# A change to a kernel

A Trainium2 kernel in raw Bass. Each change is traced through the code before it is run; then its result is given, and at the end why.

## The inputs

From the reference program:

~~~python
kernel_name = 'mk_decoder_postln_d1_seqx_r8_b22e7a'
~~~

The reference program's inputs, by name, type and shape:

~~~text
x: float32 [8, 256, 128]
ctx_1024: float32 [8, 64, 128]
mask_1x1xSxS2_fk1: float32 [1, 1, 256, 64]
L0_attn_Wq: float32 [128, 128]
L0_attn_bq: float32 [128]
L0_attn_Wk: float32 [128, 128]
L0_attn_bk: float32 [128]
L0_attn_Wv: float32 [128, 128]
L0_attn_bv: float32 [128]
L0_xattn_wq_w: float32 [128, 128]
L0_xattn_wq_b: float32 [128]
L0_xattn_wk_w: float32 [128, 128]
L0_xattn_wk_b: float32 [128]
L0_xattn_wv_w: float32 [128, 128]
L0_xattn_wv_b: float32 [128]
L0_xattn_dense_w: float32 [128, 128]
L0_xattn_dense_b: float32 [128]
L0_ffn_W1: float32 [128, 512]
L0_ffn_b1: float32 [512]
L0_ffn_W2: float32 [512, 128]
L0_ffn_b2: float32 [128]
~~~

## The kernel

This version passes the check below. Parts that the changes do not touch are left out, as marked.

~~~python
from contextlib import ExitStack
import concourse.bass as bass
from concourse import mybir
F32 = mybir.dt.float32
F32R = mybir.dt.float32r
ALU = mybir.AluOpType
ACT = mybir.ActivationFunctionType
AX = mybir.AxisListType
P = 128
B, S, D = 8, 256, 128
SC = 64
H, HD = 16, 8
FF = 512
QT = S // P
QUADS, HQ = 4, 4
PAIRS = H // 2
FC = FF // P
STRIP = 32
QROWS = HQ * HD
NROWS = 3 * QROWS
MROWS = 2 * HQ
EPS = 1e-5
MASK_SCALE = -1e9
KSCALE = HD ** -0.5
FIRST = [("ident", P), ("wq", D), ("wk", D), ("bq", 1), ("bk", 1)]
SECOND = [("cos", 2 * S), ("sin", 2 * S), ("head_of_row", HQ), ("wv", D), ("bv", D)]
LATER = [("wqx", D), ("wkx", D), ("wvx", D), ("dense", D), ("w1", FF), ("w2", FC * D), ("bqx", 1), ("bkx", 1),
         ("b1", FC), ("bvx", D), ("dense_b", D), ("b2", D), ("mask", S), ("key_of_row", 8 * SC)]
def columns(fields):
    at, n = {}, 0
    for name, width in fields:
        at[name] = (n, width)
        n += width
    return at, n
FIRST_AT, FIRST_N = columns(FIRST)
SECOND_AT, SECOND_N = columns(SECOND)
LATER_AT, LATER_N = columns(LATER)
def build(nc, x_d, ctx_d, first_d, second_d, later_d, out_d):
    with ExitStack() as ctx:
        def sb(name, shape):
            return ctx.enter_context(nc.sbuf_tensor(name, shape, F32))
        def psum(name, shape):
            return ctx.enter_context(nc.psum_tensor(name, shape, F32))
        def sem(name):
            return ctx.enter_context(nc.semaphore(name))
        def sems(name, n):
            return [sem(f"{name}{j}") for j in range(n)]
        qx_scratch = nc.dram_tensor("qx_scratch", [P, 2, S], F32, kind="Internal").ap()
        kx_scratch = nc.dram_tensor("kx_scratch", [P, 2, SC], F32, kind="Internal").ap()
# ... lines 50 to 52 left out
        def const(name):
            for array, at in ((first, FIRST_AT), (second, SECOND_AT), (later, LATER_AT)):
                if name in at:
                    return array[:, at[name][0]:at[name][0] + at[name][1]]
            raise KeyError(name)
        x_in = sb("x_in", [P, QT, D])
        x_res = sb("x_res", [P, QT, D])
# ... lines 60 to 74 left out
        ctxvT = sb("ctxvT", [P, QUADS, S])
        recip1 = sb("recip1", [P, QT * H])
        att1 = sb("att1", [P, QT, D])
        sum1 = sb("sum1", [P, QT, D])
        x1 = sb("x1", [P, QT, D])
        x1_bias = sb("x1_bias", [P, QT, D])
        x1T = sb("x1T", [P, S])
        qx = sb("qx", [P, S])
        qx_parts = sb("qx_parts", [P, 2, S])
        qx_slots = sb("qx_slots", [P, QUADS, S])
        ctxT2 = sb("ctxT2", [P, 2 * SC])
        kx = sb("kx", [P, SC])
        kx_parts = sb("kx_parts", [P, 2, SC])
# ... lines 88 to 116 left out
        prep_ps = psum("prep_ps", [P, 512])
        tail_ps = psum("tail_ps", [P, 2, 512])
# ... lines 119 to 121 left out
        x_loaded, xres_loaded, ctx_loaded = sem("x_loaded"), sem("xres_loaded"), sem("ctx_loaded")
# ... lines 123 to 135 left out
        pv_copied = sems("pv_copied", 2)
        pvT_made = sem("pvT_made")
        recip1_done, att1_done, sum1_done = sem("recip1_done"), sem("att1_done"), sem("sum1_done")
        stats_done, aggr_done, var_done, rstd_done = (sems(n, 3) for n in ("stats_done", "aggr_done", "var_done", "rstd_done"))
        x1_done, x1b_done, x1T_made, x1T_copied = sem("x1_done"), sem("x1b_done"), sem("x1T_made"), sem("x1T_copied")
        qx_made, qx_copied, qx_hi_done, qx_lo_done = sem("qx_made"), sem("qx_copied"), sem("qx_hi_done"), sem("qx_lo_done")
        qx_out, qx_slots_in = sem("qx_out"), sem("qx_slots_in")
        ctxT_made, ctxT_copied = sem("ctxT_made"), sem("ctxT_copied")
        kx_made, vx_made, kx_copied, vx_copied = sem("kx_made"), sem("vx_made"), sem("kx_copied"), sem("vx_copied")
        kx_hi_done, kx_lo_done, kx_out, kx_slots_in = sem("kx_hi_done"), sem("kx_lo_done"), sem("kx_out"), sem("kx_slots_in")
        kx_diag_done = sem("kx_diag_done")
        maxx_ready, maxx_done = sems("maxx_ready", QT), sems("maxx_done", QT)
        maxx_hi_done, maxx_split, maxxT_made, maxxT_in = sem("maxx_hi_done"), sem("maxx_split"), sem("maxxT_made"), sem("maxxT_in")
# ... lines 149 to 151 left out
        dense_made, sum2_done, x2_done, x2b_done = sem("dense_made"), sem("sum2_done"), sem("x2_done"), sem("x2b_done")
        x2T_made, x2T_copied, h_made, h_copied = sem("x2T_made"), sem("x2T_copied"), sem("h_made"), sem("h_copied")
        ffn_made, sum3_done, y_done, stored = sem("ffn_made"), sem("sum3_done"), sem("y_done"), sem("stored")
        def fixed_wait(eng):
            eng.wait_ge(first_in, 16)
        FIRST_LOOPED, END_LOOPED = 3, B - 2
        class Counts:
            def __init__(self, at):
                self.w, self.n, self.s = at("w", 3, 1), at("n", 2, 1), at("s", 1, 1)
                self.m, self.t, self.u = at("m", 0, 1), at("t", -1, 1), at("u", -2, 1)
            def dma(self, at):
                self.w_16, self.w_32, self.n_32 = at("w16", 3, 16), at("w32", 3, 32), at("n32", 2, 32)
                self.n_48, self.s_48 = at("n48", 2, 48), at("s48", 1, 48)
                self.m_16, self.m_32, self.m_48 = at("m16", 0, 16), at("m32", 0, 32), at("m48", 0, 48)
                self.t_16, self.t_48, self.u_16 = at("t16", -1, 16), at("t48", -1, 48), at("u16", -2, 16)
                return self
        def peeled(e):
            number = lambda name, k, unit: min(max(0, e + k), B) * unit
            r = Counts(number).dma(number)
            r.e = e
            r.early, r.prep, r.self_ = e + 2 < B, 0 <= e + 1 < B, 0 <= e < B
            r.mid, r.tail, r.last = 0 <= e - 1 < B, 0 <= e - 2 < B, 0 <= e - 3 < B
            r.starts_early, r.starts_prep, r.starts_self, r.starts_mid = e == -2, e == -1, e == 0, e == 1
            return r
        def iterations(eng, name, body):
            for e in range(-2, FIRST_LOOPED):
                body(peeled(e))
            registers = []
            def register(role, k, unit):
                reg = eng.alloc_register(f"{name}_{role}_runs")
                eng.reg_mov(reg, (FIRST_LOOPED + k) * unit)
                registers.append((reg, unit))
                return reg
            r = Counts(register).dma(register)
            r.early = r.prep = r.self_ = r.mid = r.tail = r.last = True
            r.starts_early = r.starts_prep = r.starts_self = r.starts_mid = False
            with eng.Fori(FIRST_LOOPED, END_LOOPED) as e:
                r.e = e
                body(r)
                for reg, unit in registers:
                    eng.reg_add(reg, reg, unit)
            for e in range(END_LOOPED, B + 3):
                body(peeled(e))
# ... lines 195 to 198 left out
            def slot_loads(g, made, used):
                sp.wait_ge(qk_lo_done, made)
                if used:
                    sp.wait_ge(exp_ready[g][1], used)
                if used:
                    sp.wait_ge(diag_done[g], used)
                for s, (qp, kp) in enumerate(((0, 2), (0, 3), (1, 2))):
                    sp.dma_start(slots[QROWS * s:QROWS * (s + 1), g, :, :],
                                 qk_parts[QROWS * g:QROWS * (g + 1), qp:kp + 1:kp - qp, :]).then_inc(slots_in[g], 16)
            def body(r):
                if r.mid:
                    fixed_wait(sp)
                    if r.t:
                        sp.wait_ge(ctxT_made, r.t)
                    for j in range(2):
                        sp.dma_start(ctx_in[j * SC:(j + 1) * SC, :], ctx_d[r.e - 1]).then_inc(ctx_loaded, 16)
                    fixed_wait(sp)
                    if r.t:
                        sp.wait_ge(sum1_done, r.t)
                    sp.dma_start(x_res[:], x_d[r.e - 1].rearrange("(t p) d -> p t d", p=P)).then_inc(xres_loaded, 16)
                if r.early:
                    if r.n:
                        fixed_wait(sp)
                        sp.wait_ge(xT_made, r.n)
                    sp.dma_start(x_in[:], x_d[r.e + 2].rearrange("(t p) d -> p t d", p=P)).then_inc(x_loaded, 16)
                if r.starts_early:
                    sp.dma_start(second[:], second_d).then_inc(second_in, 16)
                    sp.dma_start(later[:], later_d).then_inc(later_in, 16)
                if r.self_:
                    slot_loads(3, r.s, r.m)
                if r.prep:
                    slot_loads(0, r.n, r.s)
                    slot_loads(1, r.n, r.s)
                if r.mid:
                    sp.wait_ge(kx_lo_done, r.m)
                    if r.t:
                        sp.wait_ge(kx_slots_in, r.t_48)
                    sp.dma_start(kx_scratch, kx_parts[:]).then_inc(kx_out, 16)
                    sp.wait_ge(kx_out, r.m_16)
                    if r.t:
                        sp.wait_ge(kx_diag_done, r.t)
                    for s, part in enumerate((0, 1, 0)):
                        sp.dma_start(kx_slots[QROWS * s:QROWS * (s + 1), :, :],
                                     kx_scratch[:, part, :].rearrange("(g r) c -> r g c", g=QUADS)).then_inc(kx_slots_in, 16)
                    sp.wait_ge(qx_lo_done, r.m)
                    if r.t:
                        sp.wait_ge(qx_slots_in, r.t_48)
                    sp.dma_start(qx_scratch, qx_parts[:]).then_inc(qx_out, 16)
                if r.prep:
                    slot_loads(2, r.n, r.s)
                if r.mid:
                    sp.wait_ge(qx_out, r.m_16)
                    if r.t:
                        sp.wait_ge(expx_ready[1], r.t)
                    for s, part in enumerate((0, 0, 1)):
                        sp.dma_start(qx_slots[QROWS * s:QROWS * (s + 1), :, :],
                                     qx_scratch[:, part, :].rearrange("(g r) c -> r g c", g=QUADS)).then_inc(qx_slots_in, 16)
                if r.early:
                    sp.wait_ge(qk_copied, r.w)
                    if r.n:
                        sp.wait_ge(rope_sin, r.n)
                    for half in range(2):
                        sp.dma_start(qk_swapped[half:P:2, :, :], qk[1 - half:P:2, :, :]).then_inc(qk_swap_in, 16)
                if r.last:
                    fixed_wait(sp)
                    sp.wait_ge(y_done, r.u)
                    sp.dma_start(out_d[r.e - 3].rearrange("(t p) d -> p t d", p=P), y[:]).then_inc(stored, 16)
# ... lines 266 to 268 left out
        def _(pe):
# ... lines 270 to 273 left out
            def max_scores(g, t, done, free, free_count):
                pe.wait_ge(diag_done[g], done)
                if free_count:
                    pe.wait_ge(free, free_count)
                for h in range(0, HQ, 2):
                    mm = pe.matmul(scores_qk[:, h * S:(h + 2) * S], sp_r[0:NROWS, g, 0, t * P:(t + 1) * P],
                                   kd_r[0:NROWS, g, h:h + 2, :], start=True, stop=True)
                mm.then_inc(max_ready[g][t], 1)
            def exp_scores(g, half, done, free, free_count):
                if half == 0:
                    pe.wait_ge(maxT_in[g], done)
                if free_count:
                    pe.wait_ge(free, free_count)
                for j in range(2):
                    for kt in range(QT):
                        mm = pe.matmul(scores_kq[:, (2 * j + kt) * S:(2 * j + kt + 1) * S],
                                       kd_r[:, g, 2 * half + j, kt * P:(kt + 1) * P], sp_r[:, g, 0, :],
                                       start=True, stop=True)
                mm.then_inc(exp_ready[g][half], 1)
            def max_transposes(g, done):
                pe.wait_ge(max_split[g], done)
                for t in range(QT):
                    mm = pe.transpose(prep_ps[0:MROWS, t * P:(t + 1) * P], max_parts[:, g, t, :], ident)
                mm.then_inc(maxT_made[g], 1)
            def pv(g, done, previous):
                pe.wait_ge(exp_done[g][0], done)
                pe.wait_ge(exp_done[g][1], done)
                if g == 0:
                    pe.wait_ge(v_placed, done)
                    if previous:
                        pe.wait_ge(pv_copied[1], previous)
                if g == 2:
                    pe.wait_ge(pv_copied[0], done)
                for kt in range(QT):
                    for h in range(HQ):
                        mm = pe.matmul(pv_acc[STRIP * h:STRIP * (h + 1), g % 2, :], v_ones[:, kt, HQ * g + h, :],
                                       probs[:, g % 2, h, kt, :], start=(kt == 0), stop=(kt == QT - 1),
                                       tile_position=(0, STRIP * h))
                mm.then_inc(pv_done[g], 1)
            def maxx_scores(t, r):
                if t == 0:
                    if r.t:
                        pe.wait_ge(kx_diag_done, r.t)
                    if r.t:
                        pe.wait_ge(qx_slots_in, r.t_48)
                    if r.self_:
                        pe.wait_ge(max_done[1][1], r.s)
                    else:
                        pe.wait_ge(max_done[3][1], B)
                        pe.wait_ge(maxx_done[1], r.u)
                else:
                    if r.t:
                        pe.wait_ge(maxx_done[0], r.t)
                for half in range(2):
                    pe.matmul(scores_qk[:, half * 512:(half + 1) * 512], mask_r[:, t * P:(t + 1) * P], keys_r,
                              start=True, stop=False, skip_group_check=True)
                    for g in range(2 * half, 2 * half + 2):
                        mm = pe.matmul(scores_qk[:, g * 256:(g + 1) * 256], qxs_r[0:NROWS, g, t * P:(t + 1) * P],
                                       kxd_r[0:NROWS, g, :, :], start=False, stop=True, skip_group_check=True)
                mm.then_inc(maxx_ready[t], 1)
            def expx_scores(u, r):
                if u == 0:
                    if r.t:
                        pe.wait_ge(maxxT_in, r.t)
                    if r.self_:
                        pe.wait_ge(exp_done[1][1], r.s)
                    else:
                        pe.wait_ge(exp_done[3][1], B)
                        pe.wait_ge(expx_done[1], r.u)
                else:
                    if r.t:
                        pe.wait_ge(expx_done[0], r.t)
                for p in range(4 * u, 4 * u + 4):
                    o = scores_kq[:, (p % 4) * S:(p % 4 + 1) * S]
                    pe.matmul(o, keys_r[:, 0:P], mask_r, start=True, stop=False)
                    mm = pe.matmul(o, kxd_r[:, p // 2, 2 * (p % 2):2 * (p % 2) + 2, :], qxs_r[:, p // 2, :],
                                   start=False, stop=True)
                mm.then_inc(expx_ready[u], 1)
            def body(r):
                if r.starts_self:
                    pe.wait_ge(mask_step, 1)
                if r.starts_mid:
# ... lines 356 to 373 left out
                if r.tail:
                    if r.self_:
                        pe.wait_ge(maxT_in[0], r.s)
                    else:
                        pe.wait_ge(maxT_in[3], B)
                        pe.wait_ge(kx_copied, r.t)
                    pe.matmul(prep_ps[:, P:2 * P], ctxT2[:], const("wvx"), start=True, stop=True).then_inc(vx_made, 1)
                if r.last:
                    pe.wait_ge(att2T_copied, r.u)
# ... lines 383 to 385 left out
                    mm.then_inc(dense_made, 1)
                if r.self_:
                    exp_scores(0, 0, r.s, exp_done[3][1], r.m)
                if r.tail:
                    maxx_scores(0, r)
                if r.mid:
                    pv(3, r.m, r.t)
                if r.self_:
                    if r.tail:
                        pe.wait_ge(vx_copied, r.t)
                    else:
                        pe.wait_ge(maxT_in[0], r.s)
                    max_transposes(1, r.s)
                    exp_scores(0, 1, r.s, exp_done[0][0], r.s)
                if r.tail:
                    maxx_scores(1, r)
                if r.mid:
                    pe.wait_ge(ctx_loaded, r.m_32)
                    if r.self_:
                        pe.wait_ge(maxT_in[1], r.s)
                    else:
                        pe.wait_ge(vx_copied, r.t)
                    pe.transpose(prep_ps[:, 0:P], ctx_in[:], ident).then_inc(ctxT_made, 1)
                    pe.wait_ge(pv_copied[1], r.m)
                    if r.u:
                        pe.wait_ge(sum2_done, r.u)
                    for t in range(QT):
                        for g in range(QUADS):
                            mm = pe.transpose(tail_ps[:, t, g * P:(g + 1) * P], ctxvT[:, g, t * P:(t + 1) * P], ident)
                    mm.then_inc(pvT_made, 1)
                if r.self_:
                    exp_scores(1, 0, r.s, exp_done[0][1], r.s)
                if r.self_:
                    if r.tail:
                        pe.wait_ge(maxx_done[1], r.t)
                    max_scores(2, 0, r.s, max_done[1][1], r.s)
                    pv(0, r.s, r.m)
                if r.last:
                    pe.wait_ge(x2_done, r.u)
                    if r.mid:
                        pe.wait_ge(att1_done, r.m)
                    for t in range(QT):
                        mm = pe.transpose(tail_ps[:, 0, t * P:(t + 1) * P], x2[:, t, :], ident)
                    mm.then_inc(x2T_made, 1)
                if r.tail:
                    pe.wait_ge(maxx_split, r.t)
                    if r.mid:
                        pe.wait_ge(ctxT_copied, r.m)
                    else:
                        pe.wait_ge(vx_copied, r.t)
# ... lines 436 to 442 left out
                    max_scores(2, 1, r.s, max_done[2][0], r.s)
                if r.last:
                    pe.wait_ge(x2T_copied, r.u)
                    for c in range(FC):
                        mm = pe.matmul(tail_ps[:, c // 2, (c % 2) * S:(c % 2 + 1) * S], const("w1")[:, c * P:(c + 1) * P],
                                       x2T[:], start=True, stop=True)
                    mm.then_inc(h_made, 1)
                if r.mid:
                    pe.wait_ge(ctxT_copied, r.m)
                    if r.tail:
                        pe.wait_ge(maxxT_in, r.t)
                    pe.matmul(prep_ps[:, 0:SC], const("wkx"), ctxT2[:, 0:SC], start=True, stop=True).then_inc(kx_made, 1)
                if r.tail:
                    expx_scores(0, r)
                if r.self_:
                    max_scores(3, 0, r.s, max_done[2][1], r.s)
                    pv(1, r.s, r.m)
                    if r.mid:
                        pe.wait_ge(kx_copied, r.m)
                    else:
                        pe.wait_ge(maxT_in[1], r.s)
                    max_transposes(2, r.s)
                if r.tail:
                    expx_scores(1, r)
                if r.self_:
                    max_scores(3, 1, r.s, max_done[3][0], r.s)
                if r.mid:
                    pe.wait_ge(x1_done, r.m)
                    if r.last:
                        pe.wait_ge(h_copied, r.u)
                    for t in range(QT):
                        mm = pe.transpose(tail_ps[:, 0, t * P:(t + 1) * P], x1[:, t, :], ident)
                    mm.then_inc(x1T_made, 1)
                if r.last:
                    pe.wait_ge(h_copied, r.u)
                    for t in range(QT):
                        for c in range(FC):
# ... lines 480 to 495 left out
                    exp_scores(2, 0, r.s, exp_done[1][1], r.s)
                if r.prep:
                    max_scores(0, 0, r.n, max_done[3][1], r.s)
                if r.mid:
                    pe.wait_ge(x1T_copied, r.m)
                    pe.matmul(tail_ps[:, 0, S:2 * S], const("wqx"), x1T[:], start=True, stop=True).then_inc(qx_made, 1)
                if r.self_:
                    if r.prep:
                        pe.wait_ge(v_copied, r.n)
# ... lines 505 to 508 left out
                if r.tail:
# ... lines 510 to 512 left out
                    if r.mid:
                        pe.wait_ge(qx_copied, r.m)
                    for p in range(PAIRS):
                        h = p % HQ
# ... lines 517 to 549 left out
        def _(act):
            def exp(g, half, done, previous):
                act.wait_ge(exp_ready[g][half], done)
                if half == 0:
                    used = done if g >= 2 else previous
                    if used:
                        act.wait_ge(pv_done[(g + 2) % QUADS], used)
                nc.scalar.activation(probs[:, g % 2, 2 * half:2 * half + 2, :, :], scores_kq[:], ACT.Exp
                                     ).then_inc(exp_done[g][half], 1)
            def maxT(g, done):
                act.wait_ge(maxT_made[g], done)
                nc.scalar.copy(slots[NROWS:NROWS + MROWS, g, 0, :].bitcast(F32R), prep_ps[0:MROWS, 0:S]
                               ).then_inc(maxT_in[g], 1)
            def pv_copy(half, done, previous):
                act.wait_ge(pv_done[2 * half + 1], done)
                if previous:
                    act.wait_ge(pvT_made, previous)
                nc.scalar.copy(ctxvT[:, 2 * half:2 * half + 2, :], pv_acc[:]).then_inc(pv_copied[half], 1)
            def body(r):
                if r.starts_mid:
                    act.wait_ge(later_in, 16)
                if r.self_:
                    maxT(0, r.s)
                if r.mid:
                    exp(3, 1, r.m, r.t)
                if r.last:
                    act.wait_ge(att2T_made, r.u)
                    nc.scalar.copy(att2T[:], tail_ps[:, 0, 0:S]).then_inc(att2T_copied, 1)
                if r.self_:
                    exp(0, 0, r.s, r.m)
# ... lines 580 to 584 left out
                if r.mid:
                    act.wait_ge(ctxT_made, r.m)
                    if r.t:
                        act.wait_ge(vx_made, r.t)
                    nc.scalar.copy(ctxT2[:], prep_ps[:, 0:P]).then_inc(ctxT_copied, 1)
                if r.self_:
                    exp(1, 0, r.s, r.m)
                if r.last:
                    act.wait_ge(x2T_made, r.u)
                    nc.scalar.copy(x2T[:], tail_ps[:, 0, 0:S]).then_inc(x2T_copied, 1)
                if r.tail:
                    act.wait_ge(maxxT_made, r.t)
                    for g in range(QUADS):
                        ins = nc.scalar.copy(qx_slots[NROWS:NROWS + MROWS, g, :].bitcast(F32R),
                                             prep_ps[STRIP * g:STRIP * g + MROWS, 0:S])
                    ins.then_inc(maxxT_in, 1)
                if r.self_:
                    exp(1, 1, r.s, r.m)
                if r.last:
                    act.wait_ge(h_made, r.u)
                    for c in range(FC):
                        ins = nc.scalar.activation(hT[:, c, :], tail_ps[:, c // 2, (c % 2) * S:(c % 2 + 1) * S],
                                                   ACT.Relu, bias=const("b1")[:, c:c + 1])
                    ins.then_inc(h_copied, 1)
                if r.tail:
                    act.wait_ge(expx_ready[0], r.t)
                    nc.scalar.activation(probsx[:, 0:4, :], scores_kq[:], ACT.Exp).then_inc(expx_done[0], 1)
                if r.self_:
                    pv_copy(0, r.s, r.m)
                    maxT(2, r.s)
                if r.tail:
                    act.wait_ge(expx_ready[1], r.t)
                    nc.scalar.activation(probsx[:, 4:8, :], scores_kq[:], ACT.Exp).then_inc(expx_done[1], 1)
                if r.mid:
                    act.wait_ge(x1T_made, r.m)
                    nc.scalar.copy(x1T[:], tail_ps[:, 0, 0:S]).then_inc(x1T_copied, 1)
                if r.self_:
                    exp(2, 0, r.s, r.m)
                if r.mid:
                    act.wait_ge(qx_made, r.m)
                    if r.t:
                        act.wait_ge(qx_lo_done, r.t)
                    nc.scalar.activation(qx[:], tail_ps[:, 0, S:2 * S], ACT.Identity, bias=const("bqx")).then_inc(qx_copied, 1)
                if r.self_:
                    maxT(3, r.s)
                    exp(2, 1, r.s, r.m)
                if r.tail:
                    act.wait_ge(pvx_done, r.t)
                    if r.u:
                        act.wait_ge(pvxT_made, r.u)
                    nc.scalar.copy(attvT[:], tail_ps[:, 0, :]).then_inc(pvx_copied, 1)
                if r.early:
                    act.wait_ge(xT_made, r.w)
                    if r.n:
                        act.wait_ge(v_made, r.n)
                    nc.scalar.copy(xT[:], prep_ps[:, 0:S]).then_inc(xT_copied, 1)
                if r.early:
                    act.wait_ge(qk_made, r.w)
                    if r.n:
                        act.wait_ge(rope_cos, r.n)
                        act.wait_ge(qk_swap_in, r.n_32)
                    nc.scalar.activation(qk[:, 0, :], prep_ps[:, 0:S], ACT.Identity, bias=const("bq"))
                    nc.scalar.activation(qk[:, 1, :], prep_ps[:, S:2 * S], ACT.Identity, bias=const("bk")).then_inc(qk_copied, 1)
# ... lines 648 to 653 left out
        def _(dve):
# ... lines 655 to 667 left out
            def reduce(g, t, done):
                dve.wait_ge(max_ready[g][t], done)
                nc.vector.tensor_reduce(neg_max[:, g, t, :], scores_qk[:].rearrange("p (h k) -> p h k", k=S), AX.X,
                                        ALU.max, negate=True).then_inc(max_done[g][t], 1)
            def split_max(g, done):
                dve.wait_ge(max_done[g][1], done)
                nc.vector.tensor_copy(max_parts[:, g, :, 0:HQ].bitcast(F32R), neg_max[:, g, :, :]).then_inc(max_hi_done[g], 1)
                dve.wait_ge(max_hi_done[g], done)
                nc.vector.tensor_tensor(max_parts[:, g, :, HQ:MROWS].bitcast(F32R), neg_max[:, g, :, :],
                                        max_parts[:, g, :, 0:HQ], ALU.subtract).then_inc(max_split[g], 1)
            def norm_stats(n, src, src_done, done):
                dve.wait_ge(src_done, done)
                for t in range(QT):
                    ins = nc.vector.bn_stats(stats[:, n, t, :], src[:, t, :])
                ins.then_inc(stats_done[n], 1)
                fixed_wait(dve)
                dve.wait_ge(stats_done[n], done)
                for t in range(QT):
                    ins = nc.vector.bn_aggr(mean_var[:, n, t, :], stats[:, n, t, :])
                ins.then_inc(aggr_done[n], 1)
                dve.wait_ge(aggr_done[n], done)
                nc.vector.tensor_scalar(var_eps[:, n, :], mean_var[:, n, :, 1], EPS, None, ALU.add).then_inc(var_done[n], 1)
            def normalize(n, src, out, out_done, done):
                dve.wait_ge(rstd_done[n], done)
                for t in range(QT):
                    ins = nc.vector.tensor_scalar(out[:, t, :], src[:, t, :], mean_var[:, n, t, 0:1], rstd[:, n, t:t + 1],
                                                  ALU.subtract, ALU.mult)
                ins.then_inc(out_done, 1)
            def body(r):
                if r.starts_prep:
                    dve.wait_ge(later_in, 16)
                    nc.vector.tensor_copy(key_of_row[:].bitcast(F32R), const("key_of_row"))
                    nc.vector.tensor_scalar(mask_neg[:], const("mask"), MASK_SCALE, None, ALU.mult).then_inc(mask_step, 1)
                    dve.wait_ge(mask_step, 2)
                    nc.vector.tensor_copy(mask_hi[:].bitcast(F32R), mask_neg[:])
                    nc.vector.tensor_copy(mask_parts[0:SC, :].bitcast(F32R), mask_neg[0:SC, :]).then_inc(mask_step, 1)
                    dve.wait_ge(mask_step, 3)
                    nc.vector.tensor_tensor(mask_parts[SC:P, :].bitcast(F32R), mask_neg[SC:P, :], mask_hi[SC:P, :], ALU.subtract
# ... lines 706 to 722 left out
                if r.last:
                    dve.wait_ge(dense_made, r.u)
                    dve.wait_ge(x1b_done, r.u)
                    nc.vector.tensor_tensor(sum2[:], tail_ps[:, 1, 0:S].rearrange("p (t d) -> p t d", t=QT), x1_bias[:],
                                            ALU.add).then_inc(sum2_done, 1)
                    norm_stats(1, sum2, sum2_done, r.u)
                if r.tail:
                    dve.wait_ge(maxx_ready[0], r.t)
                    nc.vector.tensor_reduce(neg_maxx[:, 0:QUADS, :], scores_qk[:].rearrange("p (h k) -> p h k", k=SC), AX.X,
                                            ALU.max, negate=True).then_inc(maxx_done[0], 1)
                if r.tail:
                    dve.wait_ge(maxx_ready[1], r.t)
                    nc.vector.tensor_reduce(neg_maxx[:, QUADS:2 * QUADS, :], scores_qk[:].rearrange("p (h k) -> p h k", k=SC),
                                            AX.X, ALU.max, negate=True).then_inc(maxx_done[1], 1)
                    dve.wait_ge(maxx_done[1], r.t)
                    if r.u:
# ... lines 739 to 741 left out
                    nc.vector.tensor_tensor(maxx_parts[:, :, HQ:MROWS].bitcast(F32R), neg_maxx[:], maxx_parts[:, :, 0:HQ],
                                            ALU.subtract).then_inc(maxx_split, 1)
                if r.last:
                    normalize(1, sum2, x2, x2_done, r.u)
                if r.mid:
                    dve.wait_ge(pvT_made, r.m)
                    pvT = tail_ps[:].rearrange("p t (h c) -> p (t h) c", c=STRIP)
                    nc.vector.reciprocal(recip1[:], pvT[:, :, HD]).then_inc(recip1_done, 1)
                    dve.wait_ge(recip1_done, r.m)
                    nc.vector.tensor_tensor(att1[:].rearrange("p t (h c) -> p (t h) c", c=HD), pvT[:, :, 0:HD],
                                            recip1[:].rearrange("p (h o) -> p h o", o=1).to_broadcast([P, QT * H, HD]),
                                            ALU.mult).then_inc(att1_done, 1)
                if r.self_:
                    reduce(2, 0, r.s)
                if r.prep:
                    dve.wait_ge(rope_done, r.n)
                    for g in range(QUADS):
                        if r.s:
                            dve.wait_ge(slots_in[g], r.s_48)
                    nc.vector.tensor_copy(qk_parts[:, 0:4:2, :].bitcast(F32R), qk_rope[:]).then_inc(qk_hi_done, 1)
                if r.mid:
                    dve.wait_ge(att1_done, r.m)
                    dve.wait_ge(xres_loaded, r.m_16)
                    nc.vector.tensor_tensor(sum1[:], att1[:], x_res[:], ALU.add).then_inc(sum1_done, 1)
                if r.self_:
                    reduce(2, 1, r.s)
                    split_max(2, r.s)
                if r.mid:
                    norm_stats(0, sum1, sum1_done, r.m)
                if r.mid:
                    dve.wait_ge(kx_made, r.m)
                    if r.t:
                        dve.wait_ge(kx_lo_done, r.t)
                    nc.vector.tensor_scalar(kx[:], prep_ps[:, 0:SC], const("bkx"), KSCALE, ALU.add, ALU.mult).then_inc(kx_copied, 1)
                    dve.wait_ge(kx_copied, r.m)
                    if r.t:
                        dve.wait_ge(kx_out, r.t_16)
                    nc.vector.tensor_copy(kx_parts[:, 0, :].bitcast(F32R), kx[:]).then_inc(kx_hi_done, 1)
                    dve.wait_ge(kx_hi_done, r.m)
                    nc.vector.tensor_tensor(kx_parts[:, 1, :].bitcast(F32R), kx[:], kx_parts[:, 0, :], ALU.subtract
                                            ).then_inc(kx_lo_done, 1)
                if r.self_:
                    reduce(3, 0, r.s)
                if r.mid:
                    if r.t:
                        dve.wait_ge(x1b_done, r.t)
                        dve.wait_ge(x1T_made, r.t)
                    normalize(0, sum1, x1, x1_done, r.m)
                if r.self_:
                    reduce(3, 1, r.s)
                    split_max(3, r.s)
                if r.prep:
                    dve.wait_ge(v_made, r.n)
                    if r.s:
                        dve.wait_ge(v_placed, r.s)
                    nc.vector.tensor_copy(v_rows[:], prep_ps[:, 0:S].rearrange("p (t d) -> p t d", t=QT)).then_inc(v_copied, 1)
                if r.prep:
                    reduce(0, 0, r.n)
                if r.mid:
                    dve.wait_ge(qx_copied, r.m)
                    if r.t:
                        dve.wait_ge(qx_out, r.t_16)
                    nc.vector.tensor_copy(qx_parts[:, 0, :].bitcast(F32R), qx[:]).then_inc(qx_hi_done, 1)
                if r.last:
                    dve.wait_ge(ffn_made, r.u)
                    dve.wait_ge(x2b_done, r.u)
                    nc.vector.tensor_tensor(sum3[:], tail_ps[:, 1, 0:S].rearrange("p (t d) -> p t d", t=QT), x2_bias[:],
                                            ALU.add).then_inc(sum3_done, 1)
                    norm_stats(2, sum3, sum3_done, r.u)
                if r.prep:
                    reduce(0, 1, r.n)
                    split_max(0, r.n)
                if r.tail:
                    dve.wait_ge(pvxT_made, r.t)
                    pvxT = tail_ps[:, 1, :].rearrange("p (h c) -> p h c", c=16)
                    nc.vector.reciprocal(recip2[:], pvxT[:, :, HD]).then_inc(recip2_done, 1)
                    dve.wait_ge(recip2_done, r.t)
                    nc.vector.tensor_tensor(att2[:].rearrange("p t (h c) -> p (t h) c", c=HD), pvxT[:, :, 0:HD],
                                            recip2[:].rearrange("p (h o) -> p h o", o=1).to_broadcast([P, QT * H, HD]),
                                            ALU.mult).then_inc(att2_done, 1)
                if r.last:
                    dve.wait_ge(stored, r.u_16)
# ... lines 824 to 828 left out
            def inverse_std(n, done):
                pool.wait_ge(var_done[n], done)
                nc.gpsimd.tensor_tensor(rstd[:, n, :], var_eps[:, n, :], minus_half[:], ALU.pow).then_inc(rstd_done[n], 1)
            row_head = const("head_of_row").rearrange("p (h o) -> p h o", o=1)
            def diagonal(g, loaded, used):
                pool.wait_ge(slots_in[g], loaded)
                if used:
                    pool.wait_ge(exp_ready[g][1], used)
                nc.gpsimd.tensor_tensor(k_diag[:, g, :, :].bitcast(F32R),
                                        slots[:, g, 1:2, :].to_broadcast([P, HQ, S]),
                                        row_head.to_broadcast([P, HQ, S]), ALU.mult).then_inc(diag_done[g], 1)
# ... lines 840 to 926 left out
def kernel(**inputs):
# ... lines 928 to 938 left out
        wqx=a["L0_xattn_wq_w"].T, wkx=a["L0_xattn_wk_w"].T, wvx=a["L0_xattn_wv_w"].T, dense=a["L0_xattn_dense_w"].T,
        w1=a["L0_ffn_W1"], w2=a["L0_ffn_W2"].reshape(FC, P, D).transpose(1, 0, 2).reshape(P, FC * D),
        bqx=column(a["L0_xattn_wq_b"]), bkx=column(a["L0_xattn_wk_b"]), b1=column(a["L0_ffn_b1"]),
# ... lines 942 to 952 left out
    args = [nc.dram_tensor(n, v.shape, mybir.dt.from_np(v.dtype), kind="ExternalInput").ap() for n, v in arrays.items()]
    out = nc.dram_tensor("out", (B, S, D), F32, kind="ExternalOutput").ap()
# ... lines 955 to 957 left out
~~~

## The check

Each version is built for the chip and then run in the instruction-level simulator with its race detector on. The run must end, and the outputs must be finite and agree with the reference within bounds. A version can fail by a data race, a semaphore race, a deadlock, NaN or inf, wrong values, a read of memory that it has not written, or a refusal by the build. The simulator fills memory that was never written with NaN and refuses most reads of bytes that still belong to an earlier tile.

## Change 1, to the kernel above

~~~diff
--- before.py
+++ after.py
@@ -171,6 +171,7 @@
             r.e = e
             r.early, r.prep, r.self_ = e + 2 < B, 0 <= e + 1 < B, 0 <= e < B
             r.mid, r.tail, r.last = 0 <= e - 1 < B, 0 <= e - 2 < B, 0 <= e - 3 < B
+            r.draining = e >= B
             r.starts_early, r.starts_prep, r.starts_self, r.starts_mid = e == -2, e == -1, e == 0, e == 1
             return r
         def iterations(eng, name, body):
@@ -184,7 +185,7 @@
                 return reg
             r = Counts(register).dma(register)
             r.early = r.prep = r.self_ = r.mid = r.tail = r.last = True
-            r.starts_early = r.starts_prep = r.starts_self = r.starts_mid = False
+            r.draining = r.starts_early = r.starts_prep = r.starts_self = r.starts_mid = False
             with eng.Fori(FIRST_LOOPED, END_LOOPED) as e:
                 r.e = e
                 body(r)
@@ -349,6 +350,29 @@
                     mm = pe.matmul(o, kxd_r[:, p // 2, 2 * (p % 2):2 * (p % 2) + 2, :], qxs_r[:, p // 2, :],
                                    start=False, stop=True)
                 mm.then_inc(expx_ready[u], 1)
+            def pv_transposes(r):
+                pe.wait_ge(pv_copied[1], r.m)
+                if r.u:
+                    pe.wait_ge(sum2_done, r.u)
+                for t in range(QT):
+                    for g in range(QUADS):
+                        mm = pe.transpose(tail_ps[:, t, g * P:(g + 1) * P], ctxvT[:, g, t * P:(t + 1) * P], ident)
+                mm.then_inc(pvT_made, 1)
+            def x1_transposes(r):
+                pe.wait_ge(x1_done, r.m)
+                if r.last and not r.draining:
+                    pe.wait_ge(h_copied, r.u)
+                for t in range(QT):
+                    mm = pe.transpose(tail_ps[:, 0, t * P:(t + 1) * P], x1[:, t, :], ident)
+                mm.then_inc(x1T_made, 1)
+            def cross_q(r):
+                pe.wait_ge(x1T_copied, r.m)
+                pe.matmul(tail_ps[:, 0, S:2 * S], const("wqx"), x1T[:], start=True, stop=True).then_inc(qx_made, 1)
+            def cross_k(r):
+                pe.wait_ge(ctxT_copied, r.m)
+                if r.tail and not r.draining:
+                    pe.wait_ge(maxxT_in, r.t)
+                pe.matmul(prep_ps[:, 0:SC], const("wkx"), ctxT2[:, 0:SC], start=True, stop=True).then_inc(kx_made, 1)
             def body(r):
                 if r.starts_self:
                     pe.wait_ge(mask_step, 1)
@@ -386,9 +410,12 @@
                     mm.then_inc(dense_made, 1)
                 if r.self_:
                     exp_scores(0, 0, r.s, exp_done[3][1], r.m)
+                if r.mid and r.draining:
+                    pv(3, r.m, r.t)
+                    pv_transposes(r)
                 if r.tail:
                     maxx_scores(0, r)
-                if r.mid:
+                if r.mid and not r.draining:
                     pv(3, r.m, r.t)
                 if r.self_:
                     if r.tail:
@@ -406,15 +433,14 @@
                     else:
                         pe.wait_ge(vx_copied, r.t)
                     pe.transpose(prep_ps[:, 0:P], ctx_in[:], ident).then_inc(ctxT_made, 1)
-                    pe.wait_ge(pv_copied[1], r.m)
-                    if r.u:
-                        pe.wait_ge(sum2_done, r.u)
-                    for t in range(QT):
-                        for g in range(QUADS):
-                            mm = pe.transpose(tail_ps[:, t, g * P:(g + 1) * P], ctxvT[:, g, t * P:(t + 1) * P], ident)
-                    mm.then_inc(pvT_made, 1)
+                    if not r.draining:
+                        pv_transposes(r)
                 if r.self_:
                     exp_scores(1, 0, r.s, exp_done[0][1], r.s)
+                if r.mid and r.draining:
+                    x1_transposes(r)
+                    cross_q(r)
+                    cross_k(r)
                 if r.self_:
                     if r.tail:
                         pe.wait_ge(maxx_done[1], r.t)
@@ -429,7 +455,9 @@
                     mm.then_inc(x2T_made, 1)
                 if r.tail:
                     pe.wait_ge(maxx_split, r.t)
-                    if r.mid:
+                    if r.mid and r.draining:
+                        pe.wait_ge(kx_copied, r.m)
+                    elif r.mid:
                         pe.wait_ge(ctxT_copied, r.m)
                     else:
                         pe.wait_ge(vx_copied, r.t)
@@ -443,15 +471,14 @@
                     max_scores(2, 1, r.s, max_done[2][0], r.s)
                 if r.last:
                     pe.wait_ge(x2T_copied, r.u)
+                    if r.mid and r.draining:
+                        pe.wait_ge(qx_copied, r.m)
                     for c in range(FC):
                         mm = pe.matmul(tail_ps[:, c // 2, (c % 2) * S:(c % 2 + 1) * S], const("w1")[:, c * P:(c + 1) * P],
                                        x2T[:], start=True, stop=True)
                     mm.then_inc(h_made, 1)
-                if r.mid:
-                    pe.wait_ge(ctxT_copied, r.m)
-                    if r.tail:
-                        pe.wait_ge(maxxT_in, r.t)
-                    pe.matmul(prep_ps[:, 0:SC], const("wkx"), ctxT2[:, 0:SC], start=True, stop=True).then_inc(kx_made, 1)
+                if r.mid and not r.draining:
+                    cross_k(r)
                 if r.tail:
                     expx_scores(0, r)
                 if r.self_:
@@ -466,13 +493,8 @@
                     expx_scores(1, r)
                 if r.self_:
                     max_scores(3, 1, r.s, max_done[3][0], r.s)
-                if r.mid:
-                    pe.wait_ge(x1_done, r.m)
-                    if r.last:
-                        pe.wait_ge(h_copied, r.u)
-                    for t in range(QT):
-                        mm = pe.transpose(tail_ps[:, 0, t * P:(t + 1) * P], x1[:, t, :], ident)
-                    mm.then_inc(x1T_made, 1)
+                if r.mid and not r.draining:
+                    x1_transposes(r)
                 if r.last:
                     pe.wait_ge(h_copied, r.u)
                     for t in range(QT):
@@ -496,9 +518,8 @@
                     exp_scores(2, 0, r.s, exp_done[1][1], r.s)
                 if r.prep:
                     max_scores(0, 0, r.n, max_done[3][1], r.s)
-                if r.mid:
-                    pe.wait_ge(x1T_copied, r.m)
-                    pe.matmul(tail_ps[:, 0, S:2 * S], const("wqx"), x1T[:], start=True, stop=True).then_inc(qx_made, 1)
+                if r.mid and not r.draining:
+                    cross_q(r)
                 if r.self_:
                     if r.prep:
                         pe.wait_ge(v_copied, r.n)
@@ -565,6 +586,14 @@
                 if previous:
                     act.wait_ge(pvT_made, previous)
                 nc.scalar.copy(ctxvT[:, 2 * half:2 * half + 2, :], pv_acc[:]).then_inc(pv_copied[half], 1)
+            def x1T_copy(r):
+                act.wait_ge(x1T_made, r.m)
+                nc.scalar.copy(x1T[:], tail_ps[:, 0, 0:S]).then_inc(x1T_copied, 1)
+            def qx_copy(r):
+                act.wait_ge(qx_made, r.m)
+                if r.t:
+                    act.wait_ge(qx_lo_done, r.t)
+                nc.scalar.activation(qx[:], tail_ps[:, 0, S:2 * S], ACT.Identity, bias=const("bqx")).then_inc(qx_copied, 1)
             def body(r):
                 if r.starts_mid:
                     act.wait_ge(later_in, 16)
@@ -589,6 +618,9 @@
                     nc.scalar.copy(ctxT2[:], prep_ps[:, 0:P]).then_inc(ctxT_copied, 1)
                 if r.self_:
                     exp(1, 0, r.s, r.m)
+                if r.mid and r.draining:
+                    x1T_copy(r)
+                    qx_copy(r)
                 if r.last:
                     act.wait_ge(x2T_made, r.u)
                     nc.scalar.copy(x2T[:], tail_ps[:, 0, 0:S]).then_inc(x2T_copied, 1)
@@ -615,16 +647,12 @@
                 if r.tail:
                     act.wait_ge(expx_ready[1], r.t)
                     nc.scalar.activation(probsx[:, 4:8, :], scores_kq[:], ACT.Exp).then_inc(expx_done[1], 1)
-                if r.mid:
-                    act.wait_ge(x1T_made, r.m)
-                    nc.scalar.copy(x1T[:], tail_ps[:, 0, 0:S]).then_inc(x1T_copied, 1)
+                if r.mid and not r.draining:
+                    x1T_copy(r)
                 if r.self_:
                     exp(2, 0, r.s, r.m)
-                if r.mid:
-                    act.wait_ge(qx_made, r.m)
-                    if r.t:
-                        act.wait_ge(qx_lo_done, r.t)
-                    nc.scalar.activation(qx[:], tail_ps[:, 0, S:2 * S], ACT.Identity, bias=const("bqx")).then_inc(qx_copied, 1)
+                if r.mid and not r.draining:
+                    qx_copy(r)
                 if r.self_:
                     maxT(3, r.s)
                     exp(2, 1, r.s, r.m)
@@ -693,6 +721,40 @@
                     ins = nc.vector.tensor_scalar(out[:, t, :], src[:, t, :], mean_var[:, n, t, 0:1], rstd[:, n, t:t + 1],
                                                   ALU.subtract, ALU.mult)
                 ins.then_inc(out_done, 1)
+            def division(r):
+                dve.wait_ge(pvT_made, r.m)
+                pvT = tail_ps[:].rearrange("p t (h c) -> p (t h) c", c=STRIP)
+                nc.vector.reciprocal(recip1[:], pvT[:, :, HD]).then_inc(recip1_done, 1)
+                dve.wait_ge(recip1_done, r.m)
+                nc.vector.tensor_tensor(att1[:].rearrange("p t (h c) -> p (t h) c", c=HD), pvT[:, :, 0:HD],
+                                        recip1[:].rearrange("p (h o) -> p h o", o=1).to_broadcast([P, QT * H, HD]),
+                                        ALU.mult).then_inc(att1_done, 1)
+            def residual(r):
+                dve.wait_ge(att1_done, r.m)
+                dve.wait_ge(xres_loaded, r.m_16)
+                nc.vector.tensor_tensor(sum1[:], att1[:], x_res[:], ALU.add).then_inc(sum1_done, 1)
+            def norm1(r):
+                if r.t:
+                    dve.wait_ge(x1b_done, r.t)
+                    dve.wait_ge(x1T_made, r.t)
+                normalize(0, sum1, x1, x1_done, r.m)
+            def cross_k(r):
+                dve.wait_ge(kx_made, r.m)
+                if r.t:
+                    dve.wait_ge(kx_lo_done, r.t)
+                nc.vector.tensor_scalar(kx[:], prep_ps[:, 0:SC], const("bkx"), KSCALE, ALU.add, ALU.mult).then_inc(kx_copied, 1)
+                dve.wait_ge(kx_copied, r.m)
+                if r.t:
+                    dve.wait_ge(kx_out, r.t_16)
+                nc.vector.tensor_copy(kx_parts[:, 0, :].bitcast(F32R), kx[:]).then_inc(kx_hi_done, 1)
+                dve.wait_ge(kx_hi_done, r.m)
+                nc.vector.tensor_tensor(kx_parts[:, 1, :].bitcast(F32R), kx[:], kx_parts[:, 0, :], ALU.subtract
+                                        ).then_inc(kx_lo_done, 1)
+            def qx_high(r):
+                dve.wait_ge(qx_copied, r.m)
+                if r.t:
+                    dve.wait_ge(qx_out, r.t_16)
+                nc.vector.tensor_copy(qx_parts[:, 0, :].bitcast(F32R), qx[:]).then_inc(qx_hi_done, 1)
             def body(r):
                 if r.starts_prep:
                     dve.wait_ge(later_in, 16)
@@ -726,10 +788,16 @@
                     nc.vector.tensor_tensor(sum2[:], tail_ps[:, 1, 0:S].rearrange("p (t d) -> p t d", t=QT), x1_bias[:],
                                             ALU.add).then_inc(sum2_done, 1)
                     norm_stats(1, sum2, sum2_done, r.u)
+                if r.mid and r.draining:
+                    division(r)
+                    residual(r)
+                    norm_stats(0, sum1, sum1_done, r.m)
                 if r.tail:
                     dve.wait_ge(maxx_ready[0], r.t)
                     nc.vector.tensor_reduce(neg_maxx[:, 0:QUADS, :], scores_qk[:].rearrange("p (h k) -> p h k", k=SC), AX.X,
                                             ALU.max, negate=True).then_inc(maxx_done[0], 1)
+                if r.mid and r.draining:
+                    norm1(r)
                 if r.tail:
                     dve.wait_ge(maxx_ready[1], r.t)
                     nc.vector.tensor_reduce(neg_maxx[:, QUADS:2 * QUADS, :], scores_qk[:].rearrange("p (h k) -> p h k", k=SC),
@@ -743,14 +811,11 @@
                                             ALU.subtract).then_inc(maxx_split, 1)
                 if r.last:
                     normalize(1, sum2, x2, x2_done, r.u)
-                if r.mid:
-                    dve.wait_ge(pvT_made, r.m)
-                    pvT = tail_ps[:].rearrange("p t (h c) -> p (t h) c", c=STRIP)
-                    nc.vector.reciprocal(recip1[:], pvT[:, :, HD]).then_inc(recip1_done, 1)
-                    dve.wait_ge(recip1_done, r.m)
-                    nc.vector.tensor_tensor(att1[:].rearrange("p t (h c) -> p (t h) c", c=HD), pvT[:, :, 0:HD],
-                                            recip1[:].rearrange("p (h o) -> p h o", o=1).to_broadcast([P, QT * H, HD]),
-                                            ALU.mult).then_inc(att1_done, 1)
+                if r.mid and r.draining:
+                    cross_k(r)
+                    qx_high(r)
+                if r.mid and not r.draining:
+                    division(r)
                 if r.self_:
                     reduce(2, 0, r.s)
                 if r.prep:
@@ -759,34 +824,19 @@
                         if r.s:
                             dve.wait_ge(slots_in[g], r.s_48)
                     nc.vector.tensor_copy(qk_parts[:, 0:4:2, :].bitcast(F32R), qk_rope[:]).then_inc(qk_hi_done, 1)
-                if r.mid:
-                    dve.wait_ge(att1_done, r.m)
-                    dve.wait_ge(xres_loaded, r.m_16)
-                    nc.vector.tensor_tensor(sum1[:], att1[:], x_res[:], ALU.add).then_inc(sum1_done, 1)
+                if r.mid and not r.draining:
+                    residual(r)
                 if r.self_:
                     reduce(2, 1, r.s)
                     split_max(2, r.s)
-                if r.mid:
+                if r.mid and not r.draining:
                     norm_stats(0, sum1, sum1_done, r.m)
-                if r.mid:
-                    dve.wait_ge(kx_made, r.m)
-                    if r.t:
-                        dve.wait_ge(kx_lo_done, r.t)
-                    nc.vector.tensor_scalar(kx[:], prep_ps[:, 0:SC], const("bkx"), KSCALE, ALU.add, ALU.mult).then_inc(kx_copied, 1)
-                    dve.wait_ge(kx_copied, r.m)
-                    if r.t:
-                        dve.wait_ge(kx_out, r.t_16)
-                    nc.vector.tensor_copy(kx_parts[:, 0, :].bitcast(F32R), kx[:]).then_inc(kx_hi_done, 1)
-                    dve.wait_ge(kx_hi_done, r.m)
-                    nc.vector.tensor_tensor(kx_parts[:, 1, :].bitcast(F32R), kx[:], kx_parts[:, 0, :], ALU.subtract
-                                            ).then_inc(kx_lo_done, 1)
+                if r.mid and not r.draining:
+                    cross_k(r)
                 if r.self_:
                     reduce(3, 0, r.s)
-                if r.mid:
-                    if r.t:
-                        dve.wait_ge(x1b_done, r.t)
-                        dve.wait_ge(x1T_made, r.t)
-                    normalize(0, sum1, x1, x1_done, r.m)
+                if r.mid and not r.draining:
+                    norm1(r)
                 if r.self_:
                     reduce(3, 1, r.s)
                     split_max(3, r.s)
@@ -797,11 +847,8 @@
                     nc.vector.tensor_copy(v_rows[:], prep_ps[:, 0:S].rearrange("p (t d) -> p t d", t=QT)).then_inc(v_copied, 1)
                 if r.prep:
                     reduce(0, 0, r.n)
-                if r.mid:
-                    dve.wait_ge(qx_copied, r.m)
-                    if r.t:
-                        dve.wait_ge(qx_out, r.t_16)
-                    nc.vector.tensor_copy(qx_parts[:, 0, :].bitcast(F32R), qx[:]).then_inc(qx_hi_done, 1)
+                if r.mid and not r.draining:
+                    qx_high(r)
                 if r.last:
                     dve.wait_ge(ffn_made, r.u)
                     dve.wait_ge(x2b_done, r.u)
~~~

### Trace

1. Hunks in order.
   - `r.draining = e >= B` in `peeled`; False in the loop.
   - PE: helpers `pv_transposes`, `x1_transposes`, `cross_q`, `cross_k`. `x1_transposes` and `cross_k` drop their waits on `h_copied` and `maxxT_in` when draining.
   - PE: draining `pv(3)` and `pv_transposes` move ahead of `maxx_scores(0)`. x1T, q and k move ahead of the x2 transposes (`tail_ps`, `prep_ps`).
   - PE: the maxx transposes wait `kx_copied` instead of `ctxT_copied`. The `w1` matmuls gain a `qx_copied` wait.
   - ACT: `x1T_copy` and `qx_copy` move ahead of the x2T copy.
   - DVE: division, residual and stats 0 move ahead of the first cross max. `norm1` moves between the two maxes. `cross_k` and `qx_high` follow `normalize(1, ...)`.

2. Which trips change? `draining` means e = 8, 9, 10 with B = 8. `mid` needs e - 1 < 8, so the moved code runs only at e = 8, with m = 8, t = 7, u = 6, `self_` and `prep` False, `tail` and `last` True. The loop covers e = 3 to 5 and is unchanged. Every read of `r.draining` has a value from `peeled` or from the register version.

3. PE at e = 8, early part. The dense group follows `att2T_copied` >= 6. `pv(3, 8, 7)` waits `exp_done[3][0]` and `[3][1]` >= 8, and writes half 1 of `pv_acc`. Then `pv_transposes` waits `pv_copied[1]` >= 8. Its incrementer is `pv_copy(1, ...)`, whose call lies in omitted ACT lines and is not altered by the diff. `sum2_done` >= 6 comes from DVE's first printed `last` block, which precedes `division`. So both `tail_ps` banks are free: bank 0 by `att2T_copied`, bank 1 by `sum2_done`.

4. Does DVE block PE here? DVE runs `division` (waits `pvT_made` 8), `residual` (`xres_loaded` 128), stats 0, and then the reduce on `maxx_ready[0]` 7. PE issued the pv transposes before `maxx_scores(0)`, so the division can proceed. `maxx_scores(1)` waits `maxx_done[0]` 7, which follows without needing later PE work.

5. `norm1` waits `x1b_done` 7, `x1T_made` 7 and `rstd_done[0]` 8. The Pool body that calls `inverse_std(0, ...)` is left out. Whether Pool meets a wait on `x2_done` before it, which would close a cycle now that `norm1` precedes `normalize(1, ...)`, cannot be seen. No verdict rests on it.

6. Is dropping `h_copied` in `x1_transposes` sound? At e = 8 the `w1` matmuls for u = 6 now come after x1T. The wait would have blocked on work not yet issued, so dropping it is needed. The division's reads of bank 0 are finished: `x1_done` 8 follows `sum1`, which waited `att1_done` 8. The write of `tail_ps[:, 0, 0:S]` is ordered.

7. `cross_q` waits `x1T_copied` 8. ACT reaches `x1T_copy` after `ctxT_copied`. The ctxT transpose precedes x1T on PE, after `vx_copied` 7. So there is no circular wait among the printed lines. The matmul writes `tail_ps[:, 0, S:2 * S]`, that is columns 256 to 511 of bank 0.

8. `cross_k` drops `maxxT_in` 7. The batch-6 maxx transposes now come later, and batch 5's were copied at the previous trip's `maxxT_in` wait. `prep_ps` columns 0 to 63 follow `ctxT_copied` 8. The later maxx transposes wait `kx_copied` 8, so DVE has left that bank before they write it. DVE reaches `cross_k` after `maxx_split` and `normalize(1, ...)`, without requiring those transposes of batch 6. This place is ordered.

9. Next on PE comes the unchanged x2 block:
   `pe.wait_ge(x2_done, r.u)`, `pe.wait_ge(att1_done, r.m)`, then
   `pe.transpose(tail_ps[:, 0, t * P:(t + 1) * P], x2[:, t, :], ident)`.
   It writes columns 0 to 255 of bank 0. Meanwhile ACT's `qx_copy` executes
   `nc.scalar.activation(qx[:], tail_ps[:, 0, S:2 * S], ...)`, reading columns 256 to 511. `tail_ps` is [P, 2, 512] fp32, so one index of its middle dimension is 512 × 4 = 2048 bytes, one whole bank. The bytes are disjoint. Bank and all four partition quadrants are the same.

10. Does anything order that ACT read before the PE write? Candidates:
    - `att1_done` 8 belongs to the division, earlier than x1.
    - `x2_done` 6 comes from `normalize(1, sum2, x2, ...)`. DVE before it waits `rstd_done[1]`, `maxx_ready[1]`, `maxx_done[1]`, `x1b_done` 7, `x1T_made` 7, `rstd_done[0]` 8 and lower-numbered items. `qx_high`, which waits `qx_copied` 8, stands after `normalize(1, ...)`.
    - PE itself passed `x1T_copied` 8 and `ctxT_copied` 8; ACT issues `qx_copy` after both.
    - `pe.wait_ge(qx_copied, r.m)` was added, but inside the `w1` block, after `x2T_copied`, hence after the x2 transposes.
    Nothing printed orders them. ACT's own x2T copy follows `qx_copy`, but it protects only the later copy, not the PE write.

11. Does a disjoint column range excuse it? The Trainium skill's "PSUM — Partial Sum Buffer" says that a TensorE write and a ScalarE read on one bank and quadrant collide even with different columns, raising an error and corrupting the reader, and that guarding must be per bank × quadrant. The surrounding code follows this: the vx matmul on `prep_ps[:, P:2 * P]` waits for `kx_copied`, whose read covers only columns 0 to 63.

12. Was this ordered before? Formerly `cross_q` came after the x2T, `w1` and FFN work of the same trip, so x2T had been copied before `qx` was produced. The move reverses that. In time, `x2_done` still needs the second cross max, the split and the normalisation after `norm1`, while `qx` needs transposes, a copy and a matmul. The ACT read may often finish first, but no semaphore makes it so.

13. Remaining places. The `w1` matmuls write banks 0 and 1 after `x2T_copied` 6 and `qx_copied` 8: ordered. `qx_high` waits `qx_copied` 8 and `qx_out` 112. SP's kx and qx loads keep their waits. The new calls keep the operand shapes and engines of the removed blocks, so no operand rule changes.

14. Weighing: the finding is at e = 8, where PE's x2 transposes into bank 0 of `tail_ps` are unordered with ACT's read of `qx` from that bank. The omitted Pool order is a possible second hazard, but unseen. The forecast is an unordered PSUM bank access. The doubt left is whether it is flagged when the accesses happen not to overlap in time.

Verdict before the run: it fails with a data race (chance of passing: 27 in 100).

### Result

The version failed with a data race.

~~~text
PsumBankConflict: PSUM bank conflict (core 0): PE WRITE(tail_ps) and the earlier Activation READ(tail_ps) both use PSUM bank 6, partitions 0-31, and nothing orders them: the earlier instruction is Activation instruction #233 and engine PE is only synchronized with Activation instructions through #232.
Prior Instruction I-2406 : ACT Activation wait:S[qx_lo_done]>=7 out=[dt.float32@qx_set:[[256, 128], [1, 256]]] in=[dt.float32@tail_ps_set+256:[[1024, 128], [1, 256]], dt.float32@later_sb_set+1536:[[2694, 128], [1, 1]], 1, 0] func=ActivationFunctionType.Identity  update:S[qx_copied]++1
Current Instruction I-1828 :  PE Matmult wait:S[att1_done]>=8 out=[dt.float32@tail_ps_set:[[1024, 128], [1, 128]]] in=[dt.float32@first_sb_set:[[386, 128], [1, 128]], dt.float32@x2_set:[[256, 128], [1, 128]]] start_tensor_calc=True stop_tensor_calc=True is_transpose=True tile_size=(128, 128) tile_position=(0, 0) 
~~~

## Trying a fix

Steps 9 and 10 found this: I-1828 is the x2 transpose holding `att1_done` >= 8, I-2406 is `qx_copy`, Activation #233, and PE knows only #232. PE needs `qx_copied` 8 before the first x2 transpose; the wait before `w1` comes too late.

~~~diff
--- before.py
+++ after.py
@@ -451,4 +451,6 @@
                     if r.mid:
                         pe.wait_ge(att1_done, r.m)
+                        if r.draining:
+                            pe.wait_ge(qx_copied, r.m)
                     for t in range(QT):
                         mm = pe.transpose(tail_ps[:, 0, t * P:(t + 1) * P], x2[:, t, :], ident)
~~~

At e = 8 the transposes now start after the eighth `qx_copied`, so the read of bank 6 has ended. No cycle arises: `cross_q` precedes the wait on PE, and ACT runs `qx_copy` before its x2T copy. The later `qx_copied` wait becomes redundant. The remaining risk is a second fault later in the drain, likely in left-out Pool or pvx lines; the printed bank accesses look ordered. Chance of passing: 83 in 100.

The patched version passed the check.

The run confirms the cure: the first x2 transpose of the drain now follows ACT's read of bank 6 that fills `qx`, and no second fault shows; the patched version was not run on a chip. The older `qx_copied` wait before `w1` is left redundant. That no cycle arises rests partly on left-out lines, as `qx_copy` also waits `qx_lo_done`, whose increment is not printed; the run ends.

## Why change 1 failed

The deciding rule, stated by the Trainium skill's "PSUM — Partial Sum Buffer", is that two engines must be ordered per bank × quadrant, whatever columns they touch. Before the change, PE issued `cross_q` only after it had passed `x2T_copied`, so the x2 transposes were finished before `qx` was produced.

By the same page, an actual overlap on a chip raises `PSUM_COLLISION` and mostly corrupts the reader, here `qx`.

The trace in hindsight. Steps 9 to 11 decided it. Step 14's doubt is settled: the checker reports the missing order itself ("nothing orders them"). Step 5 rested on the left-out Pool body; the patched version keeps the same DVE order, `norm1` before `normalize(1, ...)`, and finishes, so that possible cycle does not occur. Step 3 likewise relied on the left-out `pv_copy(1, ...)` call, and the passing run shows that wait is met. Step 12's guess that the ACT read may often finish first is not tested by either run.

To carry over. When a PSUM producer and its evacuation are moved, check that waits order each of them against every access that another engine makes to the same bank and quadrant, at any columns; here the next PE write had to wait for the evacuation, and a wait placed in a later PE block does not protect it.
